# A change to a kernel

A Trainium2 kernel in raw Bass. Each change is traced through the code before it is run; then its result is given, and at the end why.

## The inputs

The reference program's inputs, by name, type and shape:

~~~text
L0_attn_x: float32 [16, 256, 128]
L0_attn_ln1_w: float32 [128]
L0_attn_ln1_b: float32 [128]
L0_attn_Wqk: float32 [32, 128]
L0_attn_bqk: float32 [32]
L0_attn_Wv: float32 [256, 128]
L0_attn_bv: float32 [256]
L0_attn_Wg: float32 [256, 128]
L0_attn_bg: float32 [256]
L0_attn_Wo: float32 [128, 256]
L0_attn_bo: float32 [128]
L0_attn_ln2_w: float32 [128]
L0_attn_ln2_b: float32 [128]
L0_attn_gamma: float32 [4, 32]
L0_attn_beta: float32 [4, 32]
L0_attn_pos_emb: float32 [65]
L0_ffn_Wr: float32 [128, 8]
L0_ffn_br: float32 [8]
L0_ffn_W1: float32 [8, 128, 512]
L0_ffn_b1: float32 [8, 512]
L0_ffn_g1: float32 [8, 512]
L0_ffn_be1: float32 [8, 512]
L0_ffn_W2: float32 [8, 512, 128]
L0_ffn_b2: float32 [8, 128]
L0_ffn_g2: float32 [8, 128]
L0_ffn_be2: float32 [8, 128]
L1_attn_Wd_q_w: float32 [128, 64]
L1_attn_Wd_q_b: float32 [64]
L1_attn_Wu_q_w: float32 [64, 128]
L1_attn_Wu_q_b: float32 [128]
L1_attn_Wq_r_w: float32 [64, 128]
L1_attn_Wq_r_b: float32 [128]
L1_attn_Wk_r_w: float32 [128, 128]
L1_attn_Wk_r_b: float32 [128]
L1_attn_Wd_kv_w: float32 [128, 64]
L1_attn_Wd_kv_b: float32 [64]
L1_attn_Wu_k_w: float32 [64, 128]
L1_attn_Wu_k_b: float32 [128]
L1_attn_Wu_v_w: float32 [64, 128]
L1_attn_Wu_v_b: float32 [128]
L1_attn_Wo_w: float32 [128, 128]
L1_attn_Wo_b: float32 [128]
L1_ffn_gate_w: float32 [8, 128]
L1_ffn_experts_gate_up: float32 [8, 352, 128]
L1_ffn_experts_down: float32 [8, 128, 176]
L1_ffn_shared_gate_w: float32 [352, 128]
L1_ffn_shared_up_w: float32 [352, 128]
L1_ffn_shared_down_w: float32 [128, 352]
L1_ffn_shared_expert_gate_w: float32 [1, 128]
~~~

## The kernel

This version passes the check below. Parts that the changes do not touch are left out, as marked.

~~~python
from collections import namedtuple
from contextlib import ExitStack
import numpy as np
import concourse.bass as bass
from concourse import mybir
F32 = mybir.dt.float32
F32R = mybir.dt.float32r
U32 = mybir.dt.uint32
I32 = mybir.dt.int32
ALU = mybir.AluOpType
ACT = mybir.ActivationFunctionType
AX = mybir.AxisListType
P = 128
B, S, D = 16, 256, 128
NT = B * S // P
TG = 4
# ... lines 17 to 27 left out
        self.sem, self.base = sem, 0
    def at(self, n):
        return n + self.base
# ... lines 31 to 49 left out
    def __init__(self, tensor, at=0):
        self.tensor, self.at = tensor, at
# ... lines 52 to 64 left out
def ln_stats(dve, p, g, n=TG):
    dve.wait_ge(p.ln_free.sem, p.ln_free.at(g))
    dve.sem_inc(p.dve_passed.sem, 1)
    for j in range(n):
        dve.bn_stats(p.ln_st[:, j, :], p.X[:, g * n + j, :]).then_inc(p.ln_stat.sem, 1)
    dve.wait_ge(p.ln_stat.sem, p.ln_stat.at(2 * n * g + n))
    dve.sem_inc(p.dve_passed.sem, 1)
    for j in range(n):
        dve.bn_aggr(p.ln_mv[:, j, :], p.ln_st[:, j, :]).then_inc(p.ln_stat.sem, 1)
def ln_scale(pool, p, g, n=TG, twice=False):
    per = 6 if twice else 2
    pool.wait_ge(p.ln_stat.sem, p.ln_stat.at(2 * n * (g + 1)))
# ... lines 77 to 100 left out
def x_transpose(pe, p, g, xn, bank, n=TG):
    pe.wait_ge(p.ln_free.sem, p.ln_free.at(g + 1))
    for j in range(n):
        ins = pe.transpose(bank[:, j * P:(j + 1) * P], xn[:, j, :], p.ident)
    ins.then_inc(p.xt.sem, 1)
def x_high(act, p, g, par, bank):
    act.wait_ge(p.xt.sem, p.xt.at(g + 1))
    act.activation(p.xh[:, par, :], bank[:], ACT.Copy).then_inc(p.xhd.sem, 1)
def x_low(dve, p, g, par, bank):
    dve.wait_ge(p.xhd.sem, p.xhd.at(g + 1))
    dve.tensor_tensor(p.xl[:, par, :], bank[:], f32(p.xh[:, par, :]), ALU.subtract).then_inc(p.xld.sem, 1)
NL = 10
def router_logits(pe, p, g, par, bank, wh, wl, n):
    pe.wait_ge(p.xld.sem, p.xld.at(g + 1))
    for j in range(TG):
        c = slice(j * P, (j + 1) * P)
        out = bank[:, j * NL:j * NL + n]
# ... lines 118 to 124 left out
def router_top(dve, p, g, bank, n):
# ... lines 126 to 128 left out
    dve.tensor_copy(lg[:, :, 0:n], bank[:, 0:TG * NL].rearrange("p (j n) -> p j n", n=NL)[:, :, 0:n])\
# ... lines 130 to 157 left out
TOP = 2
REGION = B * S + P
SLOT_TILES = TOP * NT + E
# ... lines 161 to 165 left out
SENDS = [16 * TOP * NT // RING] * RING
EARLY_SENDS = [16 * TOP * TG * sum(1 for g in range(NG) if 1 + g % 3 == n) for n in range(RING)]
NFIN = 21
BITS = 3
def route_x_pe(pe, p, g):
    pe.wait_ge(p.rn_free.sem, p.rn_free.at(g + 1))
    pe.wait_ge(p.route_xc.sem, p.route_xc.at(g))
    for j in range(TG):
        ins = pe.transpose(p.bk[6][:, j * P:(j + 1) * P], p.xs_rows[g % RING][:, j, :], p.ident)
# ... lines 175 to 180 left out
def route_rank_pe(pe, p, g, at=0):
# ... lines 182 to 184 left out
    pe.matmul(out, p.before, m, start=True, stop=False)
# ... lines 186 to 212 left out
def route_apply_dve(dve, p, g):
    if g >= RING:
        dve.wait_ge(p.sent[g % RING].sem, p.sent[g % RING].at(16 * TOP * TG * (g // RING)))
# ... lines 216 to 222 left out
def route_top_dve(dve, p, g, early=False):
# ... lines 224 to 236 left out
    if early:
        dve.tensor_tensor(p.top_d[:, g * TG:(g + 1) * TG, :], p.rt_m[:, :, 0:TOP],
                          p.rt_m[:, :, 0:1].to_broadcast([P, TG, TOP]), ALU.subtract).then_inc(p.route_top.sem, 1)
# ... lines 240 to 246 left out
    for k in range(TOP):
# ... lines 248 to 252 left out
def route_weights_dve(dve, p, g, over):
# ... lines 254 to 258 left out
    dve.scalar_tensor_tensor(out=p.weight[:, bass.ds(g * TG, TG), :], in0=p.rt_e[:, :, 0:TOP], scalar=0.5,
                             in1=p.rt_r[:].unsqueeze(2).to_broadcast([P, TG, TOP]),
                             op0=ALU.mult, op1=ALU.mult).then_inc(p.route_w.sem, 1)
def route_rows_dve(dve, p, g, k, at=0):
# ... lines 263 to 268 left out
    dve.tensor_tensor(p.rt_t[:], p.sel[:, :, tiles_g, :], p.rt_q[:].unsqueeze(1).to_broadcast([P, TOP, TG, E]),
# ... lines 270 to 286 left out
def early_turn_pe(pe, p, g, half):
# ... lines 288 to 291 left out
    for j in range(2):
        ins = pe.transpose(p.bk[5][:, j * P:(j + 1) * P], p.xs_rows[early_row(g)][:, 2 * half + j, :], p.ident)
# ... lines 294 to 320 left out
def early_apply_dve(dve, p, g):
    k = early_row(g)
    if g >= 3:
        dve.wait_ge(p.sent[k].sem, p.sent[k].at(16 * TOP * TG * (g // 3)))
# ... lines 325 to 332 left out
def early_weights_dve(dve, p):
# ... lines 334 to 338 left out
    dve.scalar_tensor_tensor(out=p.weight[:], in0=p.top_e[:], scalar=0.5,
                             in1=p.top_r[:].unsqueeze(2).to_broadcast([P, NT, TOP]),
# ... lines 341 to 391 left out
def combine_rows_dve(dve, p):
    c = p.comb_row
    dve.wait_ge(p.fin.sem, p.fin.at(NFIN))
    dve.tensor_tensor(p.c_move, p.sel[:].rearrange("p k t e -> p (k t) e"),
                      p.e_move[:].unsqueeze(1).to_broadcast([P, TOP * NT, E]), ALU.mult).then_inc(c.sem, 1)
# ... lines 397 to 401 left out
def combine_rows_pool(pool, p, g):
    pool.wait_ge(p.comb.sem, p.comb.at(TOP * TG * g))
    pool.sem_inc(p.pool_passed.sem, 1)
    pool.tensor_copy(p.take_row[:], p.out_row[:, :, bass.ds(g * TG, TG)]).then_inc(p.comb_idx.sem, 1)
def combine_pool(pool, p, g, taken, k):
    pool.wait_ge(p.comb_idx.sem, p.comb_idx.at(g + 1))
    pool.sem_inc(p.pool_passed.sem, 1)
    for j in range(TG):
        pool.indirect_dma_start(taken[k][:, j * D:(j + 1) * D], None, p.ys,
                                bass.IndirectOffsetOnAxis(ap=p.take_row[:, k, j:j + 1], axis=0)).then_inc(p.got.sem, 16)
def combine_group_pool(pool, p, g, taken):
    combine_rows_pool(pool, p, g)
    for k in range(TOP):
# ... lines 415 to 419 left out
def combine_dve(dve, p, g, taken, ks=range(TOP)):
    dve.wait_ge(p.got.sem, p.got.at(16 * TOP * TG * (g + 1)))
    for k in ks:
        dve.wait_ge(p.comb.sem, p.comb.at(TG * (TOP * g + k)))
        for j in range(TG):
            x = p.X[:, g * TG + j, :]
            dve.scalar_tensor_tensor(out=x, in0=taken[k][:, j * D:(j + 1) * D], scalar=p.weight[:, bass.ds(g * TG + j, 1), k],
                                     in1=x, op0=ALU.mult, op1=ALU.add).then_inc(p.comb.sem, 1)
# ... lines 428 to 467 left out
def unit_x_pe(pe, p, k, par):
    pe.wait_ge(p.loaded[par].sem, p.loaded[par].at(8 * TG * (k - par + 2)))
    pe.wait_ge(p.xld.sem, p.xld.at(k))
    for j in range(TG):
        ins = pe.transpose(p.bk[6][:, j * P:(j + 1) * P], p.slots[:, par, j, :], p.ident)
# ... lines 473 to 482 left out
def moe_t2(pe, p, k, j, first):
# ... lines 484 to 486 left out
    for c in range(FC):
        ins = pe.transpose(p.bk[2 + j % 2][:, c * P:(c + 1) * P], p.r[:, j, c * P:(c + 1) * P], p.ident)
# ... lines 489 to 689 left out
def early_rest_pool(pool, p):
# ... lines 691 to 693 left out
    for g in range(NG - 2, NG):
        for k in range(TOP):
# ... lines 696 to 732 left out
def moe_dve_group(dve, p, g, weights):
# ... lines 734 to 738 left out
    route_weights_dve(dve, p, g, TOP)
# ... lines 740 to 828 left out
    act.activation(p.sc[:, bass.ds(e * F, D)], p.bk[2][:, 0:D], ACT.Copy).then_inc(s.sem, 1)
def moe_last_row_pe(pe, p, e):
    pe.wait_ge(p.wts.sem, p.wts.at(NWT * e))
    pe.matmul(p.bk[1][:], p.ones_1[0:1, :], p.w1_last[:, bass.ds(e * F, F)], start=True, stop=True)\
      .then_inc(p.wlast.sem, 1)
def moe_weights_pe(pe, p, e):
    pe.wait_ge(p.wts.sem, p.wts.at(NWT * e + 1))
    for c in range(FC):
        ins = pe.matmul(p.bk[0][:, 0:D], p.ones_f[:], p.w2c[:, bass.ds((e * FC + c) * D, D)],
                        start=(c == 0), stop=(c == FC - 1))
    ins.then_inc(p.wpe.sem, 1)
    pe.wait_ge(p.wcopy.sem, p.wcopy.at(3 * e + 1))
    for c in range(FC):
        ins = pe.matmul(p.bk[2][:, 0:D], p.be1s[:, c * P:(c + 1) * P], p.sc[:, bass.ds((e * FC + c) * D, D)],
                        start=(c == 0), stop=(c == FC - 1))
    ins.then_inc(p.wpe.sem, 1)
I1, SI = 176, 352
ROWS = E * I1 + SI
HRING = 7
E1 = E + 1
NRC = E * I1 // P
NSH = -(-SI // P)
NCH = NSH + NRC
NEAR = 6
assert NRC * P == E * I1
DOWN = NCH * D
def rows_of(c):
    return slice(c * P, min((c + 1) * P, SI)) if c < NSH else slice(SI + (c - NSH) * P, SI + (c - NSH + 1) * P)
def pieces(cs):
    return [(c, e) for c in cs for e in range(E) if e * I1 < (c + 1) * P and (e + 1) * I1 > c * P]
NEAR_PIECES, FAR_PIECES = pieces(range(NEAR)), pieces(range(NEAR, NRC))
def sw_gu(pe, p, g, c, par):
    n, rows = NCH * g + c, rows_of(c)
    m = rows.stop - rows.start
    for w_h, w_l, bank, done, freed in ((p.wgh, p.wgl, p.bk[c % 2], p.gt_rows, p.silu_d),
                                        (p.wuh, p.wul, p.bk[2 + c % 2], p.up_rows, p.hid_d)):
        if not isinstance(n, int) or n >= 2:
            pe.wait_ge(freed.sem, freed.at(n - 1))
        pe.matmul(bank[0:m, :], w_h[:, rows], p.xh[:, par, :], start=True, stop=False)
        pe.matmul(bank[0:m, :], w_l[:, rows], p.xh[:, par, :], start=False, stop=False)
        pe.matmul(bank[0:m, :], w_h[:, rows], p.xl[:, par, :], start=False, stop=True).then_inc(done.sem, 1)
def sw_gates_turn_pe(pe, p, g, par, bank):
    pe.wait_ge(p.rt2.sem, p.rt2.at(7 * g + 7))
    for j in range(TG):
        ins = pe.transpose(bank[0:E, j * P:(j + 1) * P], p.gate1[:, par, j, 0:E], p.ident)
    ins.then_inc(p.gwt.sem, 1)
def sw_down(pe, p, g, c):
    n, rows = NCH * g + c, rows_of(c)
    m = rows.stop - rows.start
    pe.wait_ge(p.hid_d.sem, p.hid_d.at(n + 1))
    bank = p.bk[5 if c < NSH else 4]
    if c == 0:
        pe.wait_ge(p.sh_add.sem, p.sh_add.at(TG * g))
    if c == NSH:
        pe.wait_ge(p.r_add.sem, p.r_add.at(g))
    for j in range(TG):
        ins = pe.matmul(bank[:, j * P:(j + 1) * P], p.hT[0:m, c % HRING, j * P:(j + 1) * P],
                        p.wd[0:m, c * D:(c + 1) * D], start=(c in (0, NSH) and j == 0),
                        stop=(c in (NSH - 1, NCH - 1)), skip_group_check=True)
    if c == NSH - 1:
        ins.then_inc(p.sh_d.sem, 1)
    if c == NCH - 1:
        ins.then_inc(p.r_d.sem, 1)
def sw_x_pe(pe, p, g):
    pe.wait_ge(p.wt_d.sem, p.wt_d.at(g))
    x_transpose(pe, p, g, p.xf, p.bk[6])
def sw_pe_group(pe, p, g, par, last):
    for c in range(2, NCH):
        sw_gu(pe, p, g, c, par)
        sw_down(pe, p, g, c - 2)
        if not last:
            if c == 7:
                sw_x_pe(pe, p, g + 1)
            elif c == 8:
                router_logits(pe, p, g + 1, 1 - par, p.bk[6], p.wr1h[:], p.wr1l[:], NL)
            elif c == 11:
                sw_gates_turn_pe(pe, p, g + 1, 1 - par, p.bk[6])
    for c in range(2):
        if not last:
            sw_gu(pe, p, g + 1, c, 1 - par)
# ... lines 909 to 914 stand in the diff
    sw_gu(pe, p, 0, 1, 0)
    if not prepared:
        sw_gates_turn_pe(pe, p, 0, 0, p.bk[6])
    with pe.Fori(0, NG // 2 - 1) as i:
        sw_pe_group(pe, p, 2 * i, 0, False)
        sw_pe_group(pe, p, 2 * i + 1, 1, False)
    sw_pe_group(pe, p, NG - 2, 0, False)
    sw_pe_group(pe, p, NG - 1, 1, True)
def sw_silu(act, p, g, c):
    rows = rows_of(c)
    n, m = NCH * g + c, rows.stop - rows.start
    act.wait_ge(p.gt_rows.sem, p.gt_rows.at(n + 1))
    if not isinstance(n, int) or n >= 2:
        act.wait_ge(p.hid_d.sem, p.hid_d.at(n - 1))
    act.activation(p.sg[0:m, c % 2, :], p.bk[c % 2][0:m, :], ACT.Silu).then_inc(p.silu_d.sem, 1)
def router_shared_exp(act, p, g):
    act.activation(p.rt_g[:], p.rt_l[:, :, E], ACT.Exp, scale=-1.0).then_inc(p.rtg.sem, 1)
def sw_gates_act(act, p, g, bank):
    act.wait_ge(p.gwt.sem, p.gwt.at(g + 1))
    act.wait_ge(p.w_out.sem, p.w_out.at(16 * g))
    act.activation(p.wT[:], bank[0:E, :], ACT.Copy).then_inc(p.wt_d.sem, 1)
def sw_act_group(act, p, g, par, last):
    for c in range(2, NCH):
        if c == 8 and not last:
            x_high(act, p, g + 1, 1 - par, p.bk[6])
        sw_silu(act, p, g, c)
        if c == 10 and not last:
            router_exp(act, p, g + 1)
            router_shared_exp(act, p, g + 1)
        if c == 12 and not last:
            sw_gates_act(act, p, g + 1, p.bk[6])
    if not last:
        for c in range(2):
            sw_silu(act, p, g + 1, c)
def sw_act(act, p, prepared):
    if not prepared:
        x_high(act, p, 0, 0, p.bk[6])
        router_exp(act, p, 0)
        router_shared_exp(act, p, 0)
    sw_silu(act, p, 0, 0)
    sw_silu(act, p, 0, 1)
    if not prepared:
        sw_gates_act(act, p, 0, p.bk[6])
    with act.Fori(0, NG // 2 - 1) as i:
        sw_act_group(act, p, 2 * i, 0, False)
        sw_act_group(act, p, 2 * i + 1, 1, False)
    sw_act_group(act, p, NG - 2, 0, False)
    sw_act_group(act, p, NG - 1, 1, True)
def sw_spread_sp(sp, p, ps, done):
    for c, e in ps:
        a, z = max(e * I1 - c * P, 0), min((e + 1) * I1 - c * P, P)
        sp.dma_start(p.wb[c][a:z, :], p.wdr[e:e + 1, :].to_broadcast([z - a, W])).then_inc(done.sem, 16)
def sw_weights_sp(sp, p, g, first=False):
    sp.wait_ge(p.wt_d.sem, p.wt_d.at(g + 1))
    if not first:
        sp.wait_ge(p.w_near.sem, p.w_near.at(16 * len(NEAR_PIECES) * g))
        sp.wait_ge(p.w_far.sem, p.w_far.at(16 * len(FAR_PIECES) * g))
    sp.dma_start(p.wdr, p.wT[:]).then_inc(p.w_out.sem, 16)
    sp.wait_ge(p.w_out.sem, p.w_out.at(16 * (g + 1)))
    if not first:
        sp.wait_ge(p.mul_d.sem, p.mul_d.at(NRC * (g - 1) + NEAR))
    sw_spread_sp(sp, p, NEAR_PIECES, p.w_near)
    if not first:
        sp.wait_ge(p.mul_d.sem, p.mul_d.at(NRC * g))
    sw_spread_sp(sp, p, FAR_PIECES, p.w_far)
def sw_store_sp(sp, p, g, out):
    sp.wait_ge(p.r_add.sem, p.r_add.at(g + 1))
    sp.dma_start(out[:, g * TG:(g + 1) * TG, :], tiles(p, g)).then_inc(p.stored.sem, 16)
def sw_sp(sp, p, prepared, out):
    if not prepared:
        sw_weights_sp(sp, p, 0, True)
    for g in range(1, NG):
        sw_weights_sp(sp, p, g)
        if out is not None:
            sw_store_sp(sp, p, g - 1, out)
    if out is not None:
        sw_store_sp(sp, p, NG - 1, out)
def router_shared_gate(dve, p, g, gate):
    dve.wait_ge(p.rtg.sem, p.rtg.at(g + 1))
    dve.tensor_scalar(p.rt_g[:], p.rt_g[:], 2.0, 2.0, ALU.mult, ALU.add).then_inc(p.rt3.sem, 1)
# ... lines 995 to 1026 left out
def sw_dve_group(dve, p, g, par, last, after):
    for c in range(2, NCH):
# ... lines 1029 to 1033 left out
        if not last:
            if c < 2 + TOP and after:
                combine_dve(dve, p, g + 1, p.sw_taken, (c - 2,))
            elif c == 2 + TOP:
                if after:
                    dve.wait_ge(p.comb.sem, p.comb.at(TOP * TG * (g + 2)))
# ... lines 1040 to 1050 left out
def sw_first_dve(dve, p, bank):
    ln_stats(dve, p, 0)
    ln_apply(dve, p, 0, p.xf, P)
    x_low(dve, p, 0, 0, bank)
    router_top(dve, p, 0, bank, NL)
    sw_gates_dve(dve, p, 0, 0)
def sw_dve(dve, p, after):
    if after:
        combine_dve(dve, p, 0, p.sw_taken)
        dve.wait_ge(p.comb.sem, p.comb.at(TOP * TG))
# ... lines 1061 to 1089 left out
NB2 = 2
# ... lines 1091 to 1099 left out
def ga_fold_pe(pe, p, b):
    pe.wait_ge(p.ga_hd.sem, p.ga_hd.at(b + 1))
    pe.sem_inc(p.pe_passed.sem, 1)
    pe.matmul(p.bk[3][0:NQ, :], p.ga_fold[:], flat(p.ga_h[:]), start=True, stop=True).then_inc(p.ga_sw.sem, 1)
def ga_x_pe(pe, p, b):
    pe.wait_ge(p.ga_xc.sem, p.ga_xc.at(b))
    x_transpose(pe, p, b, p.xn[:, 0], p.bk[0], NB2)
def ga_turn_out_pe(pe, p, b):
    pe.wait_ge(p.ga_o.sem, p.ga_o.at(b + 1))
    pe.wait_ge(p.ga_y.sem, p.ga_y.at(5 * b))
    for q in range(NB2 * 2):
        ins = pe.transpose(p.bk[7][:, q * P:(q + 1) * P], p.ga_g[:, q // 2, (q % 2) * P:(q % 2 + 1) * P], p.ident)
    ins.then_inc(p.ga_otp.sem, 1)
def ga_out_pe(pe, p, b):
    pe.wait_ge(p.ga_ot.sem, p.ga_ot.at(b + 1))
    for t in range(NB2):
        for c in range(2):
            q = t * 2 + c
            ins = pe.matmul(p.bk[7][:, t * P:(t + 1) * P], p.ga_t[:, q * P:(q + 1) * P],
                            p.ga_wo[:, c * P:(c + 1) * P], start=(c == 0), stop=(c == 1))
    ins.then_inc(p.ga_wop.sem, 1)
def ga_warm_pe(pe, p, n):
    for _ in range(n // 2):
        pe.matmul(p.bk[3][NQ:P, 0:P], f32(p.w1h[:, 0:NQ]), f32(p.w1h[:, 0:P]), start=True, stop=True)
def ga_route_pe(pe, p, b, place, phase):
    g, odd = divmod(b - 4, 2)
    count_from(p, phase + 1)
    if place == "turned" and not odd and 1 <= g < NG - 2:
        early_rank_pe(pe, p, g - 1)
    elif place == "projected" and not odd and 0 <= g < NG - 2:
        early_turn_pe(pe, p, g, 0)
    elif place == "end" and not odd and 0 <= g < NG - 2:
        early_turn_pe(pe, p, g, 1)
    elif place == "turned_out" and odd and 0 <= g < NG - 2:
        early_logits_pe(pe, p, g)
    count_from(p, phase)
def ga_pe_element(pe, p, b, par, phase, behind=True, last=False):
    rp, vg = p.ga_r[:, par], p.ga_v[:, par]
    ga_warm_pe(pe, p, 2)
    pe.wait_ge(p.ga_rp.sem, p.ga_rp.at(b + 1))
    pe.wait_ge(p.ga_at.sem, p.ga_at.at(2 * b))
    for t in range(NB2):
        c = slice(t * P, (t + 1) * P)
        ins = pe.matmul(p.bk[4][:, S + t * P:S + (t + 1) * P], rp[0:QK, 1, c], rp[0:QK, 0, c], start=True, stop=True)
    ins.then_inc(p.ga_scp.sem, 1)
    ga_warm_pe(pe, p, 2)
    pe.wait_ge(p.ga_o.sem, p.ga_o.at(b))
    pe.sem_inc(p.pe_passed.sem, 1)
    for t in range(NB2):
        ins = pe.transpose(p.bk[6][:, t * NQ:(t + 1) * NQ], rp[:, 1, t * P:(t + 1) * P], p.ident[0:NQ, 0:NQ])
    ins.then_inc(p.ga_lkp.sem, 1)
    ga_route_pe(pe, p, b, "turned", phase)
    ga_warm_pe(pe, p, 2)
    if not last:
        ga_x_pe(pe, p, b + 1)
    if behind:
        ga_warm_pe(pe, p, 2)
        ga_turn_out_pe(pe, p, b - 1)
    ga_route_pe(pe, p, b, "turned_out", phase)
    ga_warm_pe(pe, p, 2)
    pe.wait_ge(p.ga_lk.sem, p.ga_lk.at(b + 1))
    pe.wait_ge(p.ga_kv.sem, p.ga_kv.at(b))
    pe.wait_ge(p.ga_at.sem, p.ga_at.at(2 * b + 1))
    pe.wait_ge(p.ga_vg.sem, p.ga_vg.at(NB2 * b + NB2))
    for t in range(NB2):
        ins = pe.matmul(p.bk[4][0:NQ, 0:H], p.ga_k[:, t * NQ:(t + 1) * NQ], vg[:, t, 0:H],
                        start=(t == 0), stop=(t == NB2 - 1))
    ins.then_inc(p.ga_kvp.sem, 1)
    if not last:
        ga_project_pe(pe, p, b + 1)
    ga_route_pe(pe, p, b, "projected", phase)
    if behind:
        ga_out_pe(pe, p, b - 1)
    if not last:
        ga_fold_pe(pe, p, b + 1)
    pe.wait_ge(p.ga_at.sem, p.ga_at.at(2 * b + 2))
    pe.wait_ge(p.ga_kv.sem, p.ga_kv.at(b + 1))
    for t in range(NB2):
        o, c = p.bk[6][:, t * H:(t + 1) * H], slice(t * P, (t + 1) * P)
        pe.matmul(o, p.ga_a[:, t, :], vg[:, t, 0:H], start=True, stop=False)
# ... lines 1180 to 1186 stand in the diff
    for b in range(B):
        ga_pe_element(pe, p, b, b % 2, phase, behind=b > 0, last=b == B - 1)
    ga_turn_out_pe(pe, p, B - 1)
    ga_out_pe(pe, p, B - 1)
def ga_x_act(act, p, b):
    act.wait_ge(p.xt.sem, p.xt.at(b + 1))
    act.wait_ge(p.ga_vgp.sem, p.ga_vgp.at(NB2 * b))
    act.activation(p.ga_xa[:], p.bk[0][:, 0:S], ACT.Copy).then_inc(p.ga_xc.sem, 1)
def ga_silu_act(act, p, b, par):
    act.wait_ge(p.ga_qkp.sem, p.ga_qkp.at(b + 1))
    act.wait_ge(p.ga_hd.sem, p.ga_hd.at(b))
    act.activation(p.ga_q[:], p.bk[0][:, S:2 * S], ACT.Silu).then_inc(p.ga_qk.sem, 1)
    if not isinstance(b, int) or b >= 1:
        act.wait_ge(p.ga_o.sem, p.ga_o.at(b - 1))
    for t in range(NB2):
        act.wait_ge(p.ga_vgp.sem, p.ga_vgp.at(NB2 * b + t + 1))
        act.activation(p.ga_v[:, par, t, :], p.bk[1 + t][:], ACT.Silu).then_inc(p.ga_vg.sem, 1)
def ga_turn_out_act(act, p, b):
    act.wait_ge(p.ga_otp.sem, p.ga_otp.at(b + 1))
    act.activation(p.ga_t, p.bk[7][:], ACT.Copy).then_inc(p.ga_ot.sem, 1)
def ga_route_act(act, p, b, place, phase):
    g, odd = divmod(b - 4, 2)
    count_from(p, phase + 1)
    if place == "turned" and odd and 0 <= g < NG - 2:
        early_turn_act(act, p, g, 1)
    elif place == "end" and not odd and 0 <= g < NG - 2:
        early_turn_act(act, p, g, 0)
    count_from(p, phase)
def ga_act_element(act, p, b, par, phase, behind=True, last=False):
    act.wait_ge(p.ga_lkp.sem, p.ga_lkp.at(b + 1))
    act.activation(p.ga_k, p.bk[6][:, 0:P], ACT.Copy).then_inc(p.ga_lk.sem, 1)
    ga_route_act(act, p, b, "turned", phase)
    if not last:
        ga_x_act(act, p, b + 1)
    if behind:
        ga_turn_out_act(act, p, b - 1)
    act.wait_ge(p.ga_kvp.sem, p.ga_kvp.at(b + 1))
    act.activation(p.ga_s, p.bk[4][0:NQ, 0:H], ACT.Copy, scale=1.0 / S).then_inc(p.ga_kv.sem, 1)
    if not last:
        ga_silu_act(act, p, b + 1, 1 - par)
    ga_route_act(act, p, b, "end", phase)
def ga_act(act, p, phase):
    ga_x_act(act, p, 0)
    ga_silu_act(act, p, 0, 0)
    for b in range(B):
        ga_act_element(act, p, b, b % 2, phase, behind=b > 0, last=b == B - 1)
    ga_turn_out_act(act, p, B - 1)
def ga_heads_dve(dve, p, b):
    dve.wait_ge(p.ga_qk.sem, p.ga_qk.at(b + 1))
    dve.wait_ge(p.ga_sw.sem, p.ga_sw.at(b))
    dve.tensor_tensor(p.ga_h[:], p.ga_q[:].unsqueeze(1).to_broadcast([P, 2, S]), p.ga_rt[:], ALU.mult)\
       .then_inc(p.ga_hd.sem, 1)
def ga_turned_dve(dve, p, b, par):
    dve.wait_ge(p.ga_sw.sem, p.ga_sw.at(b + 1))
    dve.tensor_tensor(p.ga_r[:, par], p.bk[3][0:NQ, :].rearrange("p (a s) -> p a s", a=2), p.ga_rb[:], ALU.add)\
       .then_inc(p.ga_rp.sem, 1)
def ga_moments_dve(dve, p, b):
    dve.wait_ge(p.ga_wop.sem, p.ga_wop.at(b + 1))
    dve.wait_ge(p.ga_x.sem, p.ga_x.at(NB2 * b))
    dve.tensor_tensor(p.ga_yy, p.bk[7][:, 0:S].rearrange("p (t d) -> p t d", t=NB2),
                      p.ga_bo[:].unsqueeze(1).to_broadcast([P, NB2, D]), ALU.add).then_inc(p.ga_y.sem, 1)
    dve.wait_ge(p.ga_y.sem, p.ga_y.at(5 * b + 1))
    for t in range(NB2):
        dve.bn_stats(p.ga_st[:, t, :], p.ga_yy[:, t, :]).then_inc(p.ga_y.sem, 1)
    dve.wait_ge(p.ga_y.sem, p.ga_y.at(5 * b + 3))
    dve.sem_inc(p.dve_passed.sem, 1)
    for t in range(NB2):
        dve.bn_aggr(p.ga_mv[:, t, :], p.ga_st[:, t, :]).then_inc(p.ga_y.sem, 1)
    dve.wait_ge(p.ga_y.sem, p.ga_y.at(5 * b + 5))
    for t in range(NB2):
        dve.scalar_tensor_tensor(out=p.ga_z[:, t, :], in0=p.ga_yy[:, t, :], scalar=p.ga_mv[:, t, 0:1], in1=p.ga_w2[:],
                                 op0=ALU.subtract, op1=ALU.mult).then_inc(p.ga_yn.sem, 1)
def ga_residual_dve(dve, p, b):
    dve.wait_ge(p.ga_yn.sem, p.ga_yn.at(NB2 * b + NB2))
    dve.wait_ge(p.ga_rs.sem, p.ga_rs.at(2 * b + 2))
    dve.wait_ge(p.ga_px.sem, p.ga_px.at(b + 1))
    for t in range(NB2):
        x = p.X[:, b * NB2 + t, :]
        dve.scalar_tensor_tensor(out=x, in0=p.ga_z[:, t, :], scalar=p.ga_sc[:, t:t + 1], in1=x,
                                 op0=ALU.mult, op1=ALU.add).then_inc(p.ga_x.sem, 1)
# ... lines 1267 to 1280 left out
def ga_dve_element(dve, p, b, par, phase, behind=2, last=False, more=True, group=None):
# ... lines 1282 to 1294 left out
    if group is not None:
        combine_dve(dve, p, group, p.ga_taken)
        dve.wait_ge(p.comb.sem, p.comb.at(TOP * TG * (group + 1)))
# ... lines 1298 to 1314 left out
def ga_dve(dve, p, phase):
# ... lines 1316 to 1319 left out
    dve.wait_ge(p.comb.sem, p.comb.at(TOP * TG))
# ... lines 1321 to 1345 left out
def ga_pool_pair(pool, p, i, phase, first=False, ahead=True, more=True):
    if ahead:
        combine_rows_pool(pool, p, i + 2)
    for k in range(TOP):
# ... lines 1350 to 1404 left out
HALF_BANKS = (6, 0)
# ... lines 1406 to 1428 left out
def at_turn_pe(pe, p, t, which, bank):
    for q in range(NHQ):
        src = p.at_sk[:, which, t, q * HQ:(q + 1) * HQ, :].rearrange("p h r -> p (h r)")
        ins = pe.transpose(bank[:, q * P:(q + 1) * P], src, p.ident)
# ... lines 1433 to 1442 left out
def at_maxima_rows_pe(pe, p, b, half):
    pe.wait_ge(p.at_nm.sem, p.at_nm.at(4 * b + 2 * half + 2))
    bank = p.bk[HALF_BANKS[half]]
    for q in range(NHQ // 2):
        for t in range(NB2):
            src = p.at_sk[:, 0, t, half * NH // 2 + q * HQ:half * NH // 2 + (q + 1) * HQ, :].rearrange("p h r -> p (h r)")
            ins = pe.transpose(bank[:, q * S + t * P:q * S + (t + 1) * P], src, p.ident)
# ... lines 1450 to 1489 left out
def at_out_turn_pe(pe, p, b):
# ... lines 1491 to 1493 left out
    for t in range(NB2):
        for q in range(NHQ):
            ins = pe.transpose(p.bk[OUT_BANKS[t]][:, q * P:(q + 1) * P], p.at_o[:, q, t * P:(t + 1) * P], p.ident)
    ins.then_inc(p.at_otp.sem, 1)
def at_out_back_pe(pe, p, b):
    pe.wait_ge(p.at_on.sem, p.at_on.at(4 * b + 4))
    for t in range(NB2):
        ins = pe.transpose(p.bk[6][:, t * P:(t + 1) * P], p.at_n[:, t, :], p.ident)
# ... lines 1502 to 1592 left out
    for which, c in ((0, HD), (1, 2 * HD)):
# ... lines 1594 to 1706 left out
    for which, c in ((0, 2 * HD), (1, HD)):
# ... lines 1708 to 1806 left out
_PREP = dict(ln_free=NG, ln_stat=2 * NT, ln_rs=2 * NG, xt=NG, xhd=NG, xld=NG, lg=NG, rt1=10 * NG, rt2=7 * NG, rte=NG)
EARLY_USES = dict(rn_rs=NG, rn_both=NG, route_xt=2 * NG, route_xc=2 * NG, route_e=1, route_w=3,
                  **{f"sent_{n}": u for n, u in enumerate(EARLY_SENDS)})
_ROUTE = dict(rn_free=NG, rn_stat=2 * NT, rn_rs=NG // 2, rn_both=NG // 2, route_init=1, route_xt=NG, route_xc=NG, route_lg=NG,
              route_top=10 * NG, route_e=NG, route_sel=3 * NG, route_pos=NG, route_cnt=2 * NG, route_row=4 * NG,
              route_w=3 * NG, **{f"sent_{n}": 16 * TOP * NT // RING for n in range(RING)}, route_n=1, fin=NFIN, zeroed=16 * E,
# ... lines 1813 to 1815 left out
_COMB = dict(comb_idx=NG, got=16 * TOP * NT, comb=TOP * NT)
USES = {
# ... lines 1818 to 1820 left out
    "gau": dict(_COMB, ln_free=B, ln_stat=2 * NT, ln_rs=6 * B, xt=B, ln_both=B, ga_xc=B, ga_qk=B, ga_qkp=B, ga_vg=2 * B,
                ga_vgp=2 * B, ga_hd=B, ga_sw=B, ga_rp=B, ga_lk=B, ga_lkp=B, ga_scp=B, ga_at=2 * B, ga_kv=B,
                ga_kvp=B, ga_o=B, ga_op=B, ga_ot=B, ga_otp=B, ga_y=5 * B, ga_wop=B, ga_rs=2 * B, ga_yn=NB2 * B, ga_px=B, ga_x=NB2 * B),
    "mla": dict(ln_free=B, ln_stat=2 * NT, ln_rs=2 * B, xt=B, at_xc=B, at_ctp=B, at_ct=B, at_krp=B, at_kr=B,
# ... lines 1825 to 1837 left out
TABLES = dict(ident=P, before=P, iota8=E, region0=E, tile0=NT, upto8=E * E, iota72=SLOT_TILES, places=2 * TG,
              neg_but_last=1, wr_f=E, wr_last=E, g1=E * FC, be1=E * FC)
TENSORS = {
# ... lines 1841 to 1854 left out
    "rt_q": ([P, TG, E], F32), "rt_c": ([P, E], F32), "rt_t": ([P, TOP, TG, E], F32), "chosen": ([P, TG, E], F32),
    "counts": ([P, E], F32), "sel": ([P, TOP, NT, E], F32), "row": ([P, TOP, NT], F32), "weight": ([P, NT, TOP], F32),
    "top_d": ([P, NT, TOP], F32), "top_e": ([P, NT, TOP], F32), "top_z": ([P, NT], F32), "top_r": ([P, NT], F32),
    "send_row": ([P, RING, TOP, TG], U32), "take_row": ([P, TOP, TG], U32), "out_row": ([P, TOP, NT], U32),
# ... lines 1859 to 1864 left out
    "c_row": ([P, TOP * NT], F32),
# ... lines 1866 to 1877 left out
def work_space(t):
    at = Space(t.tables)
    w = {n: at.take(P, cols) for n, cols in TABLES.items()}
    at = Space(t.sb_)
    w.update(r=at.take(P, TG, F), rT=at.take(P, 2, F), y=at.take(P, 2, TG, D))
    at = Space(t.sc)
    w.update(yo=at.take(P, 2, TG, D), slots=at.take(P, 2, TG, D), t_ge=at.take(P, SLOT_TILES, E),
             t_skip=at.take(P, SLOT_TILES, E), c_move=at.take(P, TOP * NT, E), xT=flat(t.xf[:]), be1s=t.wd[:, 0:F],
# ... lines 1886 to 1889 left out
    at = Space(t.sb_, 2 * W)
    w.update(sw_taken=(at.take(P, W), at.take(P, W)))
    more = ((Space(t.w1l_f), E), (Space(t.c2b), 2), (Space(t.g2b), 2))
    w.update(w1l=t.w1l_f[:].bitcast(F32R), wb=[room.take(P, W) for room, n in more for _ in range(n)])
    w.update(hT=Space(t.sc).take(P, HRING, W), sg=Space(t.sb_).take(P, 2, W))
    at = Space(t.sb_)
    w.update(ga_xa=at.take(P, S), ga_q=at.take(P, S), ga_h=at.take(P, 2, S), ga_r=at.take(NQ, 2, 2, S), ga_k=at.take(P, P), ga_s=at.take(NQ, H))
    w.update(ga_taken=(at.take(P, W), at.take(P, W)))
    at = Space(t.sc)
    w.update(ga_v=at.take(P, 2, NB2, 2 * H), ga_a1=at.take(P, NB2, P), ga_a=at.take(P, NB2, P),
             ga_g=at.take(P, NB2, H), ga_t=at.take(P, 4 * P))
    at = Space(t.sa, 2 * ROWS)
    w.update(ga_yy=at.take(P, NB2, D), ga_z=at.take(P, NB2, D), ga_st=at.take(P, NB2, 6), ga_mv=at.take(P, NB2, 2),
             ga_ve=at.take(P, NB2), ga_sc=at.take(P, NB2))
    at = Space(t.w2c)
    w.update(at_w=at.take(P, 2 * P), at_last=at.take(P, 2 * P), at_u=at.take(P, 2 * D), at_b=at.take(P, 4 * D),
             at_wo=at.take(P, D), at_bo=at.take(P, D), at_cos=at.take(P, S), at_sin=at.take(P, 2, S // 2))
    at = Space(t.w1h)
    w.update(at_qT=at.take(P, NHQ, S), at_qT2=at.take(P, NHQ, S), at_kT=[at.take(P, NHQ, S) for _ in range(2)])
    at = Space(t.sa)
    w.update(at_e=at.take(P, 4, NB2 * S), at_sk=at.take(P, 2, NB2, NH, HR))
    w.update(at_sk_r=w["at_sk"].bitcast(F32R))
    at = Space(t.sb_)
    w.update(at_v=at.take(P, 2, NB2, NH, HR), at_xa=at.take(P, S), at_c=at.take(P, S), at_r=at.take(P, 2, NB2, D),
             at_s=at.take(P, 2, NB2, D), at_t1=at.take(P, 2, NB2, D))
    at = Space(t.sc)
# ... lines 1916 to 1921 left out
def build(nc, io, phases=PHASES):
    with ExitStack() as ctx:
# ... lines 1924 to 1944 left out
        def _(sp):
# ... lines 1946 to 1985 left out
        def _(pool):
# ... lines 1987 to 2008 left out
        def _(act):
# ... lines 2010 to 2024 left out
        def _(dve):
# ... lines 2026 to 2045 left out
        def _(pe):
# ... lines 2047 to 2068 left out
def first_mixture_layout(inp):
# ... lines 2070 to 2075 left out
    tables = dict(
        ident=np.eye(P, dtype=np.float32), before=(n[:, None] < n[None]).astype(np.float32), iota8=rows(n[:E]),
# ... lines 2078 to 2112 left out
    ga, be = f["gamma"], f["beta"]
# ... lines 2114 to 2164 left out
~~~

## The check

Each version is built for the chip and then run in the instruction-level simulator with its race detector on. The run must end, and the outputs must be finite and agree with the reference within bounds. A version can fail by a data race, a semaphore race, a deadlock, NaN or inf, wrong values, a read of memory that it has not written, or a refusal by the build. The simulator fills memory that was never written with NaN and refuses most reads of bytes that still belong to an earlier tile. The race detector takes semaphore waits and drains, with what follows from them, as order. Queue order serves between TensorE's matmuls and transposes, except in the row-tile case below; on another engine it does not order a compute instruction's write after an earlier compute instruction's read, whatever the distance. It also counts as data races, when nothing orders them, two engines on one PSUM bank and 32-partition quadrant, reads included; two matmuls from different row tiles of one tiling mode into one bank and quadrant; and two Pool instructions in which different Q7 cores both read or both write the same 16 partitions, the cores being counted from each operand's start partition. A wait on an engine's compute instruction covers its earlier compute instructions. Most reads of SBUF or PSUM bytes last written under another tensor's name are refused, padding included.

## Change 1, to the kernel above

~~~diff
--- before.py
+++ after.py
@@ -909,6 +909,7 @@
         sw_down(pe, p, g, NCH - 2 + c)
 def sw_pe(pe, p, prepared):
     if not prepared:
+        paced_warm_pe(pe, p, p.bk[7], 4)
         x_transpose(pe, p, 0, p.xf, p.bk[6])
         router_logits(pe, p, 0, 0, p.bk[6], p.wr1h[:], p.wr1l[:], NL)
     sw_gu(pe, p, 0, 0, 0)
@@ -1180,7 +1181,19 @@
         ins = pe.matmul(o, rp[QK:NQ, 0, c], p.ga_s[QK:NQ, :], start=False, stop=True)
     ins.then_inc(p.ga_op.sem, 1)
     ga_route_pe(pe, p, b, "end", phase)
+def paced_warm_pe(pe, p, bank, n):
+    for m in range(1, TOP * TG + 1):
+        pe.wait_ge(p.got.sem, p.got.at(16 * m))
+        for _ in range(n):
+            pe.matmul(bank[:, 0:P], p.ident, p.ident, start=True, stop=True)
+    for m in range(1, TOP * TG + 1):
+        pe.wait_ge(p.comb.sem, p.comb.at(m))
+        pe.matmul(bank[:, 0:P], p.ident, p.ident, start=True, stop=True)
+    for m in range(1, 2 * NB2 + 1):
+        pe.wait_ge(p.ln_stat.sem, p.ln_stat.at(m))
+        pe.matmul(bank[:, 0:P], p.ident, p.ident, start=True, stop=True)
 def ga_pe(pe, p, phase):
+    paced_warm_pe(pe, p, p.bk[5], 4)
     ga_x_pe(pe, p, 0)
     ga_project_pe(pe, p, 0)
     ga_fold_pe(pe, p, 0)
~~~

### Trace

1. The diff, hunk by hunk.
   - `sw_pe`: when `prepared` is false, calls `paced_warm_pe(pe, p, p.bk[7], 4)` before `x_transpose`. It touches bank 7.
   - New `paced_warm_pe`: waits on `got` at 16·m for m = 1..8, on `comb` at 1..8 and on `ln_stat` at 1..4. Its matmuls are `bank[:, 0:P]` from `p.ident` and `p.ident`. It increments nothing.
   - `ga_pe`: calls the same helper on `p.bk[5]` before `ga_x_pe(pe, p, 0)`.

2. Operands. `p.ident` comes from the first table in `work_space`, [128,128], and is already the identity operand of every `pe.transpose` in these phases. As stationary operand it has 128 columns, as moving operand 128 columns. The output is 128 fp32 columns = 512 bytes of a 2 KiB bank. `start=True, stop=True` makes each matmul its own group. Nothing new is read, no space is taken, and the result is not read. The operands are legal.

3. Counts, first loop. With `TOP = 2` and `TG = 4`, m runs 1..8 and the waits are 16, 32, ..., 128. In `combine_pool` each of four `indirect_dma_start` calls has `.then_inc(p.got.sem, 16)`. Over k = 0 and 1, group 0 gives 8·16 = 128, so the last wait is reachable where group 0 is gathered. `_COMB` allots 16·TOP·NT = 16·64 = 1024.

4. Counts, second and third loops. `combine_dve` increments `comb` by 1 for each of 2·4 instructions, giving 8. In GAU, `ln_stats` with n = NB2 = 2 gives 2 from `bn_stats` and 2 from `bn_aggr`, total 4. With n = TG = 4, the four `bn_stats` alone give 4. All thresholds are reachable without a later PE result: the first `ln_stats` waits `ln_free.at(0)`.

5. Is there a cycle through PE? Before the change, PE's first instruction in `x_transpose` already waited for `ln_free.at(1)`, after the first normalisation and therefore after group 0's combine. The new waits are earlier events on that chain. In SW, a case with `prepared` false and `after` false would leave `got` without increments. The phase dispatch is left out, so this is unresolved; `sw_first_dve` points to the prepared form for a phase without a combine. Printed lines show no deadlock.

6. Do the new matmuls collide in bank 5 or 7? The first matmul follows `got` ≥ 16, so at least one gather of the expert output `p.ys` has finished. The gathers depend on the indices and on the expert rows. The preceding phase's final PSUM evacuations feed those rows, although the lines that join them are left out. In GAU, bank 7 is not used by the warm-up and bank 5 is next used by `early_turn_pe` at b = 4 at the earliest. In SW, bank 5 belongs to `sw_down` and bank 7 appears in no printed SW function. Two warm matmuls into one bank use the full 128 rows, one row tile, so queue order on TensorE serves. No data race is shown.

7. Are the waits on `comb` and `ln_stat` determined? Take `comb.at(3)`. The increments come from one VectorE queue, one per instruction. The Trainium skill's PSUM page states that this queue is strict FIFO, so the third increment is that of the third instruction. Between k = 0 and k = 1 the code even waits `comb.at(TG * (TOP * g + k))`. The same holds for `ln_stat.at(1..4)`: `bn_aggr` follows a wait for all `bn_stats`. These close.

8. Is `got.at(16)` determined? In `combine_pool`, g = 0, k = 0, the lines are one wait for `comb_idx.at(1)`, one `sem_inc`, then `for j in range(TG): pool.indirect_dma_start(...).then_inc(p.got.sem, 16)`. No wait stands between j = 0, 1, 2 and 3. All four DMAs are in flight together on the one semaphore.
   - First trip, m = 1: a value of 16 can come from j = 0 whole, from j = 1 finishing earlier, or from partial completions of several.
   - Middle trip, m = 4: 64 can be made up of j = 0..3 of k = 0. Whether k = 1's gathers wait for them is in left-out lines, but `combine_pool` itself has no wait on `got`, so a mixture with k = 1 is open.
   - Last trip, m = 8: 128 needs all eight, so only this threshold is determined.
   The Trainium skill's DMA page states that each participating engine posts its own +1 and that two DMAs in flight on one semaphore can fill each other's count. It also states that completion is not FIFO.

9. Does an existing wait already accept such a threshold? `combine_dve` waits only `16 * TOP * TG * (g + 1)`, for g = 0 the full 128. `sent` is waited at 16·TOP·TG multiples, `w_near` and `w_far` at 16 times all pieces. Each is the total of what has been issued. The new waits 16..112 are the first printed ones that stop inside a batch of unordered DMAs.

10. Does it help that nothing is read after these waits? The matmuls read only `p.ident`, so no data depends on which gather landed. The check, however, counts a wait that different increments can meet as a fault in itself. That at least three increments can meet `got.at(16)` holds on every schedule, in both `ga_pe` and `sw_pe` when not prepared.

11. Weighing. Values are untouched, spaces are unchanged, and the banks appear free. The deadlock through a phase without a combine rests on unseen dispatch. The intermediate `got` thresholds stand in printed code, and would be met first at the start of GAU. The forecast is a semaphore race on `got`; the remaining chance of a pass is that the simulator treats gathers of one Pool queue as completing in order.

Verdict before the run: it fails with a semaphore race (chance of passing: 22 in 100).

### Result

The version failed with a semaphore race.

~~~text
SemaphoreRace: PE (I-14049) waits for semaphore $191 got >= 16, which can be met by Pool (I-2585) (incremented it to 16) and also by Pool (I-2608) (incremented it to 128): on hardware the wait may pass after either.
~~~

## Trying a fix

Step 8 found it: `got >= 16` on $191 is its m = 1 wait; Pool's I-2585 (to 16) and I-2608 (to 128) are unordered gathers, either able to meet it. Only 128 is determined, so both callers need that one wait before the helper's first matmuls.

~~~diff
--- before.py
+++ after.py
@@ -1183,6 +1183,6 @@
     ga_route_pe(pe, p, b, "end", phase)
 def paced_warm_pe(pe, p, bank, n):
-    for m in range(1, TOP * TG + 1):
-        pe.wait_ge(p.got.sem, p.got.at(16 * m))
+    pe.wait_ge(p.got.sem, p.got.at(16 * TOP * TG))
+    for _ in range(TOP * TG):
         for _ in range(n):
             pe.matmul(bank[:, 0:P], p.ident, p.ident, start=True, stop=True)
~~~

The wait for 128 counts all eight gathers of group 0, as `combine_dve` does. Group 1's gathers follow `comb` at 8, hence VectorE's own wait for those increments, so they cannot stand in. The 32 matmuls stay and start later, which only strengthens their order after earlier bank users. The `comb` and `ln_stat` waits count one VectorE queue. Left over: a hidden conflict on bank 5 or 7, or a refused intermediate `comb` count. Chance of passing: 82 in 100.

The patched version passed the check.

The run confirms that one wait for 128, all eight gathers of group 0, closes the race; the patched version was not run on a chip. It cures the fault: no undetermined threshold is left in the helper, and both callers get the mended line. It gives up the pacing by single gathers, so the 32 matmuls no longer run between them. No run tested the calls on banks 5 and 7 separately.

## Why change 1 failed

A wait for a count needs determined increments; among equal increments, as the 16s on `got` here, an uncounted one is harmless only when it is ordered after the wait or after the increments that the wait counted. That is the check's rule, and the Trainium skill's DMA page gives the ground for it. Before the change, `combine_dve` waited on `got` only for whole groups, and a later group's gathers stood behind its `comb` increments.

On a chip the threshold would be equally undetermined, but the matmuls behind it read only `p.ident`, and the later chain still waits for all 128 through `combine_dve`. So only the moment of the warm-up would vary, and no printed result would be harmed.

The trace in hindsight. The forecast before the first run was right, and step 8 decided it. The message bears on its open point: an increment to 128 is the eighth of group 0, so it is likely a k = 1 gather, in flight together with those of k = 0. Step 6's "at least one gather of the expert output `p.ys` has finished" is false: as step 8 says, 16 can be made up of partial completions of several gathers, so the count shows only that gathers were issued.

Step 9 is not refuted in "The new waits 16..112 are the first printed ones that stop inside a batch of unordered DMAs", but it was not fully shown: `unit_x_pe` waits `p.loaded[par].at(8 * TG * (k - par + 2))`, 64 for k = par, and the increments of `loaded` are not printed, so whether 64 is a whole batch cannot be checked there.

Step 5's deadlock doubt and step 6's order against the earlier phase's bank use rested on left-out lines. The patched version waits for the full 128 before its first matmuls, keeps the `comb` and `ln_stat` waits, and passes, so neither fault shows in what the check ran. Whether that takes in every phase order is not printed.

To carry over. When a change adds a wait for a count, check that each increment that the wait does not count is ordered after the wait or after the increments that it counts. A value inside a batch of unordered DMAs fails this test, even if nothing is read behind the wait; the batch's total passes it where the next batch is ordered behind those increments.
